# A change to a kernel

A Trainium2 kernel in raw Bass for eight cores. Each change is traced through the code before it is run; then its result is given, and at the end why.

## The inputs

From the reference program:

~~~python
kernel_name = 'mk_flamingo_gated_d1_seqx_r4_6cda47'
~~~

The reference program's inputs, by name, type and shape, before any split over the cores:

~~~text
x: float32 [16, 256, 512]
ctx_2048: float32 [16, 256, 512]
g_xattn: float32 [1]
g_ffn: float32 [1]
L0_xattn_time_decay: float32 [512]
L0_xattn_time_first: float32 [512]
L0_ffn_gate_w: float32 [8, 512]
L0_ffn_wd: float32 [8, 128, 512]
L0_ffn_bd: float32 [8, 128]
L0_ffn_wu: float32 [8, 512, 128]
L0_ffn_bu: float32 [8, 512]
L0_ffn_ws_d: float32 [128, 512]
L0_ffn_bs_d: float32 [128]
L0_ffn_ws_u: float32 [512, 128]
L0_ffn_bs_u: float32 [512]
~~~

## The kernel

This version passes the check below.

~~~python
import numpy as np
import concourse.bass as bass
from concourse import mybir
from contextlib import ExitStack
B, T, C = 16, 256, 512
NE, BOT = 8, 128
P = 128
CORES = 8
ROWS = B * T // CORES
NT = ROWS // P
TILES_PER_SEQ = T // P
NC = C // P
NH = NE + 1
NG, PER_G = 3, 3
GROUP_H = PER_G * BOT
GROUP = [NE + GROUP_H, GROUP_H, GROUP_H]
GROUP_AT = [0, NC * GROUP[0], NC * (GROUP[0] + GROUP[1])]
WD_COLS = NC * sum(GROUP)
SLOT = P + 1
KB = 64
SPLIT_UP = 3
Y_AFTER, NORM_AFTER = [6, 5, 5], [9, 8, 8]
EPS = 1e-5
O_ID = 0
O_TD = O_ID + P
O_TF = O_TD + NC
O_GX = O_TF + NC
O_IOTA = O_GX + 2
N_SMALL = O_IOTA + NE
def build(nc, x, ctx, smalls, bias_up, bias_down, w_down, w_up, out):
    F32, F32R, U32 = mybir.dt.float32, mybir.dt.float32r, mybir.dt.uint32
    ACT = mybir.ActivationFunctionType
    ALU = mybir.AluOpType
    EXP_TANH, LN_EXP, GELU_TANH = "exp_and_others", "natural_log_exp_and_others", "gelu_and_others"
    x_d = x.rearrange("(t p) c -> t p c", p=P)
    ctx_d = ctx.rearrange("(t p) c -> t p c", p=P)
    out_d = out.rearrange("(t p) c -> t p c", p=P)
    stack = ExitStack()
    with stack:
        def sb(name, shape, dt=F32):
            return stack.enter_context(nc.sbuf_tensor(name, shape, dt))
        def ps(name, shape):
            return stack.enter_context(nc.psum_tensor(name, shape, F32))
        def sem(name):
            return stack.enter_context(nc.semaphore(name))
        wd_raw = sb("wd_raw", [P, WD_COLS])
        wu_raw = sb("wu_raw", [P, NH, C])
        wd_hi = sb("wd_hi", [P, WD_COLS], F32R)
        wd_lo = sb("wd_lo", [P, WD_COLS], F32R)
        wu_hi = sb("wu_hi", [P, NH, C], F32R)
        wu_lo = sb("wu_lo", [P, NH, C], F32R)
        bu_raw = sb("bu_raw", [KB, C])
        bu = sb("bu", [P, C], F32R)
        bd_raw = sb("bd_raw", [NH, BOT])
        bd_hi, bd_lo = sb("bd_hi", [NH, BOT], F32R), sb("bd_lo", [NH, BOT], F32R)
        bd = sb("bd", [P, sum(GROUP)], F32R)
        pm = sb("pm", [P, P], F32R)
        sm = sb("sm", [P, N_SMALL])
        xs = sb("xs", [P, NT, C])
        pk = sb("pk", [P, NT, C])
        cv = sb("cv", [P, NT, C])
        nd = sb("nd", [P, 2, NC, 2, SLOT])
        decay_row = sb("decay_row", [P, NC, 2, SLOT])
        recip = sb("recip", [P, 2, NC, P])
        normed = sb("normed", [P, C])
        n_hi = sb("n_hi", [P, NC, P], F32R)
        n_lo = sb("n_lo", [P, NC, P], F32R)
        act_h = sb("act_h", [P, NG, PER_G, BOT])
        h_all = sb("h_all", [P, NH, P])
        h_hi = sb("h_hi", [P, NH, P], F32R)
        h_lo = sb("h_lo", [P, NH, P], F32R)
        combT = sb("combT", [P, P], F32R)
        rate, decay = sb("rate", [P, NC]), sb("decay", [P, NC])
        s_old, s_new = sb("s_old", [P, NC]), sb("s_new", [P, NC])
        th2, tg = sb("th2", [P, 2]), sb("tg", [P, 2])
        mhalf = sb("mhalf", [P, 1])
        bn1, mv1 = sb("bn1", [P, NT, 6]), sb("mv1", [P, NT, 2])
        ve1, rs1, nm1 = sb("ve1", [P, NT]), sb("rs1", [P, NT]), sb("nm1", [P, NT])
        bn2, mv2 = sb("bn2", [P, NT, 6]), sb("mv2", [P, NT, 2])
        ve2, rs2 = sb("ve2", [P, NT]), sb("rs2", [P, NT])
        lg, top = sb("lg", [P, NT, NE]), sb("top", [P, NT, 8])
        topi = sb("topi", [P, NT, 8], U32)
        gap, th = sb("gap", [P, NT]), sb("th", [P, NT])
        first, both = sb("first", [P, NT, NE]), sb("both", [P, NT, 2, NE])
        share = sb("share", [P, NT, NH])
        parts = sb("parts", [P, NT, 2, KB // 2], F32R)
        front_ps = ps("front_ps", [P, NC, 2, P])
        down_ps = ps("down_ps", [P, NG, C])
        hT_ps = ps("hT_ps", [P, 2, C])
        up_ps = ps("up_ps", [P, C])
        ident = sm[:, O_ID:O_ID + P]
        iota = sm[:, O_IOTA:O_IOTA + NE]
        def wd_at(w, g, c):
            at = GROUP_AT[g] + c * GROUP[g]
            return w[:, at:at + GROUP[g]]
        def wd_pair(w, g, half):
            at, n = GROUP_AT[g] + 2 * half * GROUP[g], 2 * GROUP[g]
            return w[:, at:at + n]
        def group_bias(g):
            at = sum(GROUP[:g])
            return bd[:, at:at + GROUP[g]]
        HALVES, WHOLE = [(0, 2), (2, NC)], [(0, NC)]
        PARTS = [HALVES] + [WHOLE] * (NT - 1)
        CUTS = [HALVES] * NT
        def count_to(of, t, part=-1):
            before = sum(len(q) for q in of[:t])
            return before + (len(of[t]) if part < 0 else part + 1)
        def parts_to(t, part=-1):
            return count_to(PARTS, t, part)
        def cuts_to(t, part=-1):
            return count_to(CUTS, t, part)
        def low_to(t, g):
            return NG * (t - SPLIT_UP) + g + 1
        small_in, bu_in, bd_in = sem("small_in"), sem("bu_in"), sem("bd_in")
        x_in = [sem(f"x_in{t}") for t in range(NT)]
        ctx_in = [sem(f"ctx_in{t}") for t in range(NT)]
        wd_in = [sem(f"wd_in{g}") for g in range(NG)]
        wu_in = [sem(f"wu_in{g}") for g in range(NG)]
        out_done = [sem(f"out_done{t}") for t in range(NT)]
        wd_hi_done, wd_lo_done = [sem(f"wd_hi_done{g}") for g in range(NG)], sem("wd_lo_done")
        wd_neg_done, wd_sum_done = sem("wd_neg_done"), sem("wd_sum_done")
        wu_hi_done, wu_neg_done = sem("wu_hi_done"), sem("wu_neg_done")
        wu_lo_done = [sem(f"wu_lo_done{g}") for g in range(NG)]
        bu_zero, bu_hi_done, bu_done = sem("bu_zero"), sem("bu_hi_done"), sem("bu_done")
        bd_zero, bd_hi_done, bd_lo_done, bd_done = sem("bd_zero"), sem("bd_hi_done"), sem("bd_lo_done"), sem("bd_done")
        pm_done, comb_zero, parts_zero = sem("pm_done"), sem("comb_zero"), sem("parts_zero")
        u_split, tanh_done, tg_done = sem("u_split"), sem("tanh_done"), sem("tg_done")
        decay_step, scales_done, decay_row_done = sem("decay_step"), sem("scales_done"), sem("decay_row_done")
        row_zero = sem("row_zero")
        mhalf_done, share0_done = sem("mhalf_done"), sem("share0_done")
        bn1_done, mv1_done, ve1_done = sem("bn1_done"), sem("mv1_done"), sem("ve1_done")
        rs1_done, nm1_done = sem("rs1_done"), sem("nm1_done")
        p_done, pT_half = sem("p_done"), sem("pT_half")
        pv_done, pT_done = sem("pv_done"), sem("pT_done")
        sc_done, carry_done, scan_done, nd_done = sem("sc_done"), sem("carry_done"), sem("scan_done"), sem("nd_done")
        ln_done, r0_done, dr_done, r1_done = sem("ln_done"), sem("r0_done"), sem("dr_done"), sem("r1_done")
        y_done, yT_done, x1_done = sem("y_done"), sem("yT_done"), sem("x1_done")
        bn2_done, mv2_done, ve2_done = sem("bn2_done"), sem("mv2_done"), sem("ve2_done")
        rs2_done = sem("rs2_done")
        norm_done, normT_done = sem("norm_done"), sem("normT_done")
        n_hi_done, n_lo_done = sem("n_hi_done"), sem("n_lo_done")
        down_done, gate_step, th_done = sem("down_done"), sem("gate_step"), sem("th_done")
        parts_step, combT_sb = sem("parts_step"), sem("combT_sb")
        gelu_done, hT_done = sem("gelu_done"), sem("hT_done")
        scale_done, scale_act_done = sem("scale_done"), sem("scale_act_done")
        h_out_done, h_lo_done = sem("h_out_done"), sem("h_lo_done")
        up_done, fin_done = sem("up_done"), sem("fin_done")
        GS = 8
        block = stack.enter_context(nc.Block())
        @block.sync
        def _(sp):
            def load_x(t):
                sp.dma_start(xs[:, t, :], x_d[t]).then_inc(x_in[t], 16)
            def load_ctx(t):
                sp.dma_start(cv[:, t, :], ctx_d[t]).then_inc(ctx_in[t], 16)
            def load_down(g):
                at = slice(GROUP_AT[g], GROUP_AT[g] + NC * GROUP[g])
                sp.dma_start(wd_raw[:, at], w_down[:, at]).then_inc(wd_in[g], 16)
            def load_up(g):
                at = slice(PER_G * g, PER_G * (g + 1))
                sp.dma_start(wu_raw[:, at, :].rearrange("p n c -> p (n c)"),
                             w_up[:, PER_G * g * C:PER_G * (g + 1) * C]).then_inc(wu_in[g], 16)
            load_x(0)
            load_ctx(0)
            load_x(1)
            load_ctx(1)
            sp.dma_start(bd_raw[:, :], bias_down).then_inc(bd_in, 16)
            load_down(0)
            load_x(2)
            load_down(2)
            load_down(1)
            sp.dma_start(bu_raw[:, :], bias_up).then_inc(bu_in, 16)
            load_ctx(2)
            load_up(0)
            load_up(1)
            sp.wait_ge(down_done, NG)
            load_up(2)
            load_x(3)
            load_ctx(3)
            for t in range(NT):
                sp.wait_ge(fin_done, t + 1)
                sp.dma_start(out_d[t], xs[:, t, :]).then_inc(out_done[t], 16)
            for t in range(NT):
                sp.wait_ge(out_done[t], 16)
        @block.tensor
        def _(pe):
            def keep_warm(n):
                for _ in range(n):
                    nc.tensor.matmul(up_ps[:, 0:P], ident, ident, start=True, stop=True)
            def front_part(t, half, k):
                src = (cv, pk)[k]
                for c in (2 * half, 2 * half + 1):
                    last = nc.tensor.transpose(front_ps[:, c, k, :], src[:, t, c * P:(c + 1) * P], ident)
                return last
            def transpose_first():
                for half in range(2):
                    pe.wait_ge(p_done, half + 1)
                    front_part(0, half, 1)
                    pe.wait_ge(pv_done, half + 1)
                    front_part(0, half, 0).then_inc(pT_done, 1)
            def transpose_front(t):
                pe.wait_ge(pv_done, parts_to(t))
                for half in range(2):
                    pe.wait_ge(nd_done, NC * (t - 1) + 2 * half + 2)
                    front_part(t, half, 1)
                    front_part(t, half, 0).then_inc(pT_done, 1)
            def transpose_y(t):
                if t >= 1:
                    pe.wait_ge(gelu_done, NG * (t - 1) + 2)
                for part, (a, b) in enumerate(CUTS[t]):
                    pe.wait_ge(y_done, cuts_to(t, part))
                    for c in range(a, b):
                        last = nc.tensor.transpose(down_ps[:, 1, c * P:(c + 1) * P], nd[:, t % 2, c, 0, 0:P], ident)
                last.then_inc(yT_done, 1)
            def transpose_normed(t):
                pe.wait_ge(norm_done, t + 1)
                if t >= 1:
                    pe.wait_ge(gelu_done, NG * (t - 1) + 3)
                for c in range(NC):
                    last = nc.tensor.transpose(down_ps[:, 2, c * P:(c + 1) * P], normed[:, c * P:(c + 1) * P], ident)
                last.then_inc(normT_done, 1)
            def add_bias(g):
                nc.tensor.matmul(down_ps[:, g, 0:GROUP[g]], pm[:, :], group_bias(g), start=False, stop=True) \
                    .then_inc(down_done, 1)
            def down_high(t, g):
                acc = down_ps[:, g, 0:GROUP[g]]
                if t >= 1:
                    pe.wait_ge(gelu_done, NG * (t - 1) + g + 1)
                if g == 0 and t >= 1:
                    pe.wait_ge(gate_step, GS * (t - 1) + 1)
                if g == 1:
                    pe.wait_ge(x1_done, t + 1)
                if g == 2:
                    pe.wait_ge(n_lo_done, t + 1)
                if t == 0:
                    pe.wait_ge(wd_hi_done[g], 2)
                for c in range(NC):
                    pe.wait_ge(n_hi_done, parts_to(t, c // 2 if len(PARTS[t]) > 1 else 0))
                    nc.tensor.matmul(acc, n_hi[:, c, :], wd_at(wd_hi, g, c), start=(c == 0), stop=False)
            def down_low(t, g):
                acc = down_ps[:, g, 0:GROUP[g]]
                pe.wait_ge(n_lo_done, t + 1)
                for c in range(NC):
                    nc.tensor.matmul(acc, n_lo[:, c, :], wd_at(wd_hi, g, c), start=False, stop=False)
                for c in range(NC):
                    if g == NG - 1 and c == NC // 2:
                        transpose_h(t, 0)
                    if t == 0 and g < NG - 1:
                        pe.wait_ge(wd_lo_done, NC * g + c + 1)
                    elif t == 0 and c == 0:
                        pe.wait_ge(wd_sum_done, 16)
                    nc.tensor.matmul(acc, n_hi[:, c, :], wd_at(wd_lo, g, c), start=False, stop=False)
                if t == 0 and g == 0:
                    pe.wait_ge(bd_done, 32)
                    pe.wait_ge(pm_done, 2)
                add_bias(g)
            def transpose_h(t, g):
                j = NG * t + g
                if (t, g) == (0, 1):
                    pe.wait_ge(scale_act_done, 1)
                else:
                    pe.wait_ge(scale_done, j + 1 if j < 1 else j)
                if j >= 2:
                    pe.wait_ge(h_out_done, j - 1)
                    if (j - 2) // NG >= SPLIT_UP:
                        pe.wait_ge(h_lo_done, low_to((j - 2) // NG, (j - 2) % NG))
                for i in range(PER_G):
                    last = nc.tensor.transpose(hT_ps[:, j % 2, i * P:(i + 1) * P], act_h[:, g, i, :], ident)
                last.then_inc(hT_done, 1)
            def transpose_shares(t):
                pe.wait_ge(parts_step, 2 * t + 2)
                pe.wait_ge(h_out_done, NG * t + 1)
                if t >= SPLIT_UP:
                    pe.wait_ge(h_lo_done, low_to(t, 0))
                nc.tensor.transpose(hT_ps[0:KB, t % 2, GROUP_H:GROUP_H + P],
                                    parts[:, t, :, :].rearrange("p k e -> p (k e)").bitcast(F32),
                                    ident)
            def add_shares(t):
                pe.wait_ge(combT_sb, t + 1)
                if t == 0:
                    pe.wait_ge(bu_done, 1)
                nc.tensor.matmul(up_ps[:, :], combT[:, :], bu[:, :], start=False, stop=False)
            def up_plain(t, i):
                g = i // PER_G
                pe.wait_ge(h_out_done, NG * t + g + 1)
                if i == 0 and t >= 1:
                    pe.wait_ge(fin_done, t)
                if t == 0:
                    pe.wait_ge(wu_in[g], 16)
                if i == NH - 1:
                    add_shares(t)
                mm = nc.tensor.matmul(up_ps[:, :], h_all[:, i, :], wu_raw[:, i, :], start=(i == 0), stop=(i == NH - 1))
                if i % PER_G == PER_G - 1:
                    mm.then_inc(up_done, 1)
            def up(t, g):
                j = NG * t + g
                if g == 0:
                    pe.wait_ge(fin_done, t)
                pe.wait_ge(h_out_done, j + 1)
                at = range(PER_G * g, PER_G * (g + 1))
                if t == SPLIT_UP:
                    pe.wait_ge(wu_hi_done, PER_G * (g + 1))
                for i in at:
                    nc.tensor.matmul(up_ps[:, :], h_hi[:, i, :], wu_hi[:, i, :], start=(i == 0), stop=False)
                pe.wait_ge(h_lo_done, low_to(t, g))
                for i in at:
                    nc.tensor.matmul(up_ps[:, :], h_lo[:, i, :], wu_hi[:, i, :], start=False, stop=False)
                if g == NG - 1:
                    add_shares(t)
                if t == SPLIT_UP:
                    pe.wait_ge(wu_lo_done[g], 16)
                for i in at:
                    last = nc.tensor.matmul(up_ps[:, :], h_hi[:, i, :], wu_lo[:, i, :], start=False,
                                            stop=(i == NH - 1))
                last.then_inc(up_done, 1)
            pe.wait_ge(small_in, 16)
            keep_warm(8)
            transpose_first()
            keep_warm(26)
            transpose_y(0)
            keep_warm(13)
            transpose_normed(0)
            keep_warm(2)
            down_high(0, 0)
            down_high(0, 1)
            down_low(0, 0)
            transpose_front(1)
            down_low(0, 1)
            down_high(0, 2)
            down_low(0, 2)
            transpose_h(0, 1)
            for t in range(NT):
                if t >= 1:
                    for g in range(NG):
                        down_high(t, g)
                        down_low(t, g)
                    transpose_h(t, 1)
                if t < SPLIT_UP:
                    for i in range(PER_G):
                        up_plain(t, i)
                    transpose_shares(t)
                    transpose_h(t, 2)
                    for i in range(3, Y_AFTER[t]):
                        up_plain(t, i)
                    transpose_y(t + 1)
                    up_plain(t, Y_AFTER[t])
                    if t + 2 < NT:
                        transpose_front(t + 2)
                    for i in range(Y_AFTER[t] + 1, NORM_AFTER[t]):
                        up_plain(t, i)
                    transpose_normed(t + 1)
                    for i in range(NORM_AFTER[t], NH):
                        up_plain(t, i)
                else:
                    up(t, 0)
                    transpose_shares(t)
                    transpose_h(t, 2)
                    up(t, 1)
                    up(t, 2)
        @block.scalar
        def _(act):
            def exp_k(t):
                act.wait_ge(nm1_done, t + 1)
                for a, b in PARTS[t]:
                    nc.scalar.activation(pk[:, t, a * P:b * P], xs[:, t, a * P:b * P], ACT.Exp,
                                         bias=nm1[:, t:t + 1], scale=rs1[:, t:t + 1]).then_inc(p_done, 1)
            def decay_rows(half):
                at = slice(2 * half, 2 * half + 2)
                nc.scalar.activation(decay_row[:, at, :, 1:SLOT],
                                     decay[:, at].unsqueeze(2).unsqueeze(3).to_broadcast([P, 2, 2, P]),
                                     ACT.Copy).then_inc(decay_row_done, 1)
            def scan_copy(t, half):
                if t >= 2:
                    act.wait_ge(y_done, cuts_to(t - 2))
                    act.wait_ge(carry_done, t)
                act.wait_ge(pT_done, 2 * t + half + 1)
                for c in (2 * half, 2 * half + 1):
                    nc.scalar.activation(nd[:, t % 2, c, :, 1:SLOT], front_ps[:, c, :, :],
                                         ACT.Copy, scale=s_old[:, c:c + 1]).then_inc(sc_done, 1)
            def reciprocals(t, part):
                a, b = CUTS[t][part]
                act.wait_ge(nd_done, NC * t + b)
                if t >= 2:
                    act.wait_ge(y_done, cuts_to(t - 2))
                nc.scalar.activation(recip[:, t % 2, a:b, :], nd[:, t % 2, a:b, 1, 0:P], ACT.Ln).then_inc(ln_done, 1)
                act.wait_ge(ln_done, cuts_to(t, part))
                nc.scalar.activation(recip[:, t % 2, a:b, :], recip[:, t % 2, a:b, :], ACT.Exp,
                                     scale=-1.0).then_inc(r0_done, 1)
            def norm_hi(t):
                act.wait_ge(normT_done, t + 1)
                if t >= 1:
                    act.wait_ge(down_done, NG * t)
                for a, b in PARTS[t]:
                    nc.scalar.activation(n_hi[:, a:b, :].rearrange("p c n -> p (c n)"),
                                         down_ps[:, 2, a * P:b * P], ACT.Copy).then_inc(n_hi_done, 1)
            def gelu(t, g):
                j = NG * t + g
                act.wait_ge(down_done, j + 1)
                if t >= 1:
                    act.wait_ge(hT_done, j - NG + 1)
                if g == 0:
                    act.wait_ge(gate_step, GS * t + 1)
                at = GROUP[g] - GROUP_H
                nc.scalar.activation(act_h[:, g, :, :].rearrange("p i b -> p (i b)"), down_ps[:, g, at:at + GROUP_H],
                                     ACT.Gelu).then_inc(gelu_done, 1)
            def gate_tanh(t):
                act.wait_ge(gate_step, GS * t + 3)
                nc.scalar.activation(th[:, t:t + 1], gap[:, t:t + 1], ACT.Tanh, scale=-0.5).then_inc(th_done, 1)
            def h_out(t, g):
                j = NG * t + g
                act.wait_ge(hT_done, j + 1)
                to = h_all if t < SPLIT_UP else h_hi
                if t not in (0, SPLIT_UP):
                    act.wait_ge(up_done, j - NG + 1)
                nc.scalar.activation(to[:, PER_G * g:PER_G * (g + 1), :].rearrange("p i n -> p (i n)"),
                                     hT_ps[:, j % 2, 0:GROUP_H], ACT.Copy).then_inc(h_out_done, 1)
            def shares_copy(t):
                act.wait_ge(hT_done, NG * t + NG)
                if t >= 1:
                    act.wait_ge(up_done, NG * t)
                else:
                    act.wait_ge(comb_zero, 1)
                nc.scalar.activation(combT[0:KB, :], hT_ps[0:KB, t % 2, GROUP_H:GROUP_H + P],
                                     ACT.Copy).then_inc(combT_sb, 1)
            def down_high(g, half):
                act.wait_ge(wd_in[g], 16)
                nc.scalar.activation(wd_pair(wd_hi, g, half), wd_pair(wd_raw, g, half),
                                     ACT.Copy).then_inc(wd_hi_done[g], 1)
            def down_negate(g, half):
                nc.scalar.activation(wd_pair(wd_lo, g, half), wd_pair(wd_raw, g, half),
                                     ACT.Copy, scale=-1.0).then_inc(wd_neg_done, 1)
            def scale_h(t, g):
                j = NG * t + g
                act.wait_ge(gelu_done, j + 1)
                act.wait_ge(gate_step, GS * t + GS)
                for i in range(PER_G):
                    e = PER_G * g + i
                    last = nc.scalar.activation(act_h[:, g, i, :], act_h[:, g, i, :], ACT.Copy,
                                                scale=share[:, t, e:e + 1])
                last.then_inc(scale_act_done, 1)
            def up_high(i):
                act.wait_ge(wu_in[i // PER_G], 16)
                nc.scalar.activation(wu_hi[:, i, :], wu_raw[:, i, :], ACT.Copy).then_inc(wu_hi_done, 1)
            def up_negate(i):
                act.wait_ge(wu_in[i // PER_G], 16)
                nc.scalar.activation(wu_lo[:, i, :], wu_raw[:, i, :], ACT.Copy, scale=-1.0).then_inc(wu_neg_done, 1)
            nc.scalar.dma_start(sm[:, :], smalls).then_inc(small_in, 16)
            nc.scalar.preload_act_table_set(EXP_TANH)
            act.wait_ge(small_in, 16)
            nc.scalar.activation(th2[:, :], sm[:, O_GX:O_GX + 2], ACT.Tanh).then_inc(tanh_done, 1)
            nc.scalar.preload_act_table_set(LN_EXP)
            nc.scalar.activation(rate[:, :], sm[:, O_TD:O_TD + NC], ACT.Exp).then_inc(decay_step, 1)
            act.wait_ge(decay_step, 1)
            nc.scalar.activation(decay[:, :], rate[:, :], ACT.Exp, scale=-1.0).then_inc(decay_step, 1)
            exp_k(0)
            act.wait_ge(u_split, 2)
            nc.scalar.activation(s_old[:, :], s_old[:, :], ACT.Exp, scale=-1.0).then_inc(scales_done, 1)
            nc.scalar.activation(s_new[:, :], s_new[:, :], ACT.Exp).then_inc(scales_done, 1)
            act.wait_ge(decay_step, 2)
            decay_rows(0)
            act.wait_ge(scales_done, 1)
            scan_copy(0, 0)
            scan_copy(0, 1)
            decay_rows(1)
            act.wait_ge(bd_in, 16)
            nc.scalar.activation(bd_hi[:, :], bd_raw[:, :], ACT.Copy).then_inc(bd_hi_done, 1)
            reciprocals(0, 0)
            down_high(0, 0)
            reciprocals(0, 1)
            down_high(0, 1)
            down_high(2, 0)
            down_negate(2, 0)
            down_high(2, 1)
            down_negate(2, 1)
            down_high(1, 0)
            norm_hi(0)
            down_high(1, 1)
            exp_k(1)
            nc.scalar.preload_act_table_set(GELU_TANH)
            act.wait_ge(bu_in, 16)
            act.wait_ge(bu_zero, 1)
            nc.scalar.activation(bu[0:KB, :], bu_raw[:, :], ACT.Copy).then_inc(bu_hi_done, 1)
            scan_copy(1, 0)
            scan_copy(1, 1)
            gelu(0, 0)
            gate_tanh(0)
            gelu(0, 1)
            scale_h(0, 1)
            h_out(0, 0)
            gelu(0, 2)
            nc.scalar.preload_act_table_set(LN_EXP)
            h_out(0, 1)
            reciprocals(1, 0)
            reciprocals(1, 1)
            exp_k(2)
            nc.scalar.preload_act_table_set(GELU_TANH)
            shares_copy(0)
            h_out(0, 2)
            scan_copy(2, 0)
            scan_copy(2, 1)
            norm_hi(1)
            gelu(1, 0)
            gate_tanh(1)
            gelu(1, 1)
            up_high(0)
            h_out(1, 0)
            gelu(1, 2)
            nc.scalar.preload_act_table_set(LN_EXP)
            h_out(1, 1)
            reciprocals(2, 0)
            reciprocals(2, 1)
            exp_k(3)
            nc.scalar.preload_act_table_set(GELU_TANH)
            shares_copy(1)
            h_out(1, 2)
            up_negate(0)
            scan_copy(3, 0)
            scan_copy(3, 1)
            norm_hi(2)
            up_high(1)
            up_negate(1)
            up_high(2)
            gelu(2, 0)
            gate_tanh(2)
            up_negate(2)
            gelu(2, 1)
            up_high(3)
            h_out(2, 0)
            gelu(2, 2)
            nc.scalar.preload_act_table_set(LN_EXP)
            h_out(2, 1)
            reciprocals(3, 0)
            reciprocals(3, 1)
            nc.scalar.preload_act_table_set(GELU_TANH)
            up_negate(3)
            shares_copy(2)
            h_out(2, 2)
            up_high(4)
            up_negate(4)
            up_high(5)
            up_negate(5)
            norm_hi(3)
            for i in range(6, NH):
                up_high(i)
            for i in range(6, NH):
                up_negate(i)
            gelu(3, 0)
            gate_tanh(3)
            gelu(3, 1)
            h_out(3, 0)
            gelu(3, 2)
            h_out(3, 1)
            shares_copy(3)
            h_out(3, 2)
        @block.vector
        def _(dve):
            V = nc.vector
            def measure1(t):
                dve.wait_ge(x_in[t], 16)
                V.bn_stats(bn1[:, t, :], xs[:, t, :]).then_inc(bn1_done, 1)
            def merge1(t):
                dve.wait_ge(bn1_done, t + 1)
                V.bn_aggr(mv1[:, t, :], bn1[:, t, :]).then_inc(mv1_done, 1)
                dve.wait_ge(mv1_done, t + 1)
                V.tensor_scalar(ve1[:, t:t + 1], mv1[:, t, 1:2], EPS, None, ALU.add).then_inc(ve1_done, 1)
            def shift1(t):
                dve.wait_ge(rs1_done, t + 1)
                V.scalar_tensor_tensor(nm1[:, t:t + 1], mv1[:, t, 0:1], -1.0, rs1[:, t:t + 1], ALU.mult,
                                       ALU.mult).then_inc(nm1_done, 1)
            def weigh_ctx(t):
                dve.wait_ge(ctx_in[t], 16)
                for part, (a, b) in enumerate(PARTS[t]):
                    at = slice(a * P, b * P)
                    dve.wait_ge(p_done, parts_to(t, part))
                    V.tensor_tensor(cv[:, t, at], cv[:, t, at], pk[:, t, at], ALU.mult).then_inc(pv_done, 1)
            def carry(t):
                before = nd[:, t % 2, :, :, 0:1]
                if t >= 2:
                    dve.wait_ge(y_done, cuts_to(t - 2))
                if t % TILES_PER_SEQ == 0:
                    V.memset(before, 0.0).then_inc(carry_done, 1)
                else:
                    dve.wait_ge(scan_done, 2 * t)
                    V.tensor_copy(before, nd[:, (t - 1) % 2, :, :, P:SLOT]).then_inc(carry_done, 1)
            def scan(t, half):
                at = slice(2 * half, 2 * half + 2)
                dve.wait_ge(sc_done, NC * t + 2 * half + 2)
                dve.wait_ge(carry_done, t + 1)
                if t == 0:
                    dve.wait_ge(row_zero, 1)
                    dve.wait_ge(decay_row_done, half + 1)
                row = nd[:, t % 2, at, :, :].rearrange("p c k s -> p (c k s)")
                V.tensor_tensor_scan(row, decay_row[:, at, :, :].rearrange("p c k s -> p (c k s)"), row, 0.0,
                                     ALU.mult, ALU.add).then_inc(scan_done, 1)
            def present(t, half):
                dve.wait_ge(scan_done, 2 * t + half + 1)
                if t == 0:
                    dve.wait_ge(scales_done, 2)
                for c in (2 * half, 2 * half + 1):
                    V.scalar_tensor_tensor(nd[:, t % 2, c, :, 0:P], front_ps[:, c, :, :],
                                           s_new[:, c:c + 1], nd[:, t % 2, c, :, 0:P], ALU.mult,
                                           ALU.add).then_inc(nd_done, 1)
            def quotient(t, part):
                a, b = CUTS[t][part]
                r = recip[:, t % 2, a:b, :]
                num, den = nd[:, t % 2, a:b, 0, 0:P], nd[:, t % 2, a:b, 1, 0:P]
                dve.wait_ge(r0_done, cuts_to(t, part))
                V.tensor_tensor(den, den, r, ALU.mult).then_inc(dr_done, 1)
                dve.wait_ge(dr_done, cuts_to(t, part))
                V.scalar_tensor_tensor(r, den, 2.0, r, ALU.subtract, ALU.mult).then_inc(r1_done, 1)
                dve.wait_ge(r1_done, cuts_to(t, part))
                V.tensor_tensor(num, num, r, ALU.mult).then_inc(y_done, 1)
            def residual(t):
                dve.wait_ge(yT_done, t + 1)
                if t == 0:
                    dve.wait_ge(tg_done, 2)
                V.scalar_tensor_tensor(xs[:, t, :], down_ps[:, 1, :], tg[:, 0:1], xs[:, t, :], ALU.mult,
                                       ALU.add).then_inc(x1_done, 1)
            def stats2(t):
                dve.wait_ge(x1_done, t + 1)
                V.bn_stats(bn2[:, t, :], xs[:, t, :]).then_inc(bn2_done, 1)
                dve.wait_ge(bn2_done, t + 1)
                V.bn_aggr(mv2[:, t, :], bn2[:, t, :]).then_inc(mv2_done, 1)
                dve.wait_ge(mv2_done, t + 1)
                V.tensor_scalar(ve2[:, t:t + 1], mv2[:, t, 1:2], EPS, None, ALU.add).then_inc(ve2_done, 1)
            def norm(t):
                dve.wait_ge(rs2_done, t + 1)
                if t >= 1:
                    dve.wait_ge(normT_done, t)
                V.tensor_scalar(normed[:, :], xs[:, t, :], mv2[:, t, 0:1], rs2[:, t:t + 1], ALU.subtract,
                                ALU.mult).then_inc(norm_done, 1)
            def norm_lo(t):
                dve.wait_ge(n_hi_done, parts_to(t))
                if t >= 1:
                    dve.wait_ge(down_done, NG * t)
                V.tensor_tensor(n_lo[:, :, :].rearrange("p c n -> p (c n)"), down_ps[:, 2, :],
                                n_hi[:, :, :].rearrange("p c n -> p (c n)").bitcast(F32),
                                ALU.subtract).then_inc(n_lo_done, 1)
            def routing(t):
                base = GS * t
                dve.wait_ge(down_done, NG * t + 1)
                V.tensor_copy(lg[:, t, :], down_ps[:, 0, 0:NE]).then_inc(gate_step, 1)
                dve.wait_ge(gate_step, base + 1)
                V.max(top[:, t, :], lg[:, t, :]).then_inc(gate_step, 1)
                dve.wait_ge(gate_step, base + 2)
                V.tensor_tensor(gap[:, t:t + 1], top[:, t, 0:1], top[:, t, 1:2], ALU.subtract).then_inc(gate_step, 1)
                V.max_index(topi[:, t, :], top[:, t, :], lg[:, t, :]).then_inc(gate_step, 1)
                dve.wait_ge(gate_step, base + 4)
                V.tensor_scalar(first[:, t, :], iota, topi[:, t, 0:1], None, ALU.is_equal).then_inc(gate_step, 1)
                dve.wait_ge(gate_step, base + 5)
                V.scalar_tensor_tensor(both[:, t, 0, :], iota, topi[:, t, 1:2], first[:, t, :], ALU.is_equal,
                                       ALU.add).then_inc(gate_step, 1)
                V.scalar_tensor_tensor(both[:, t, 1, :], iota, topi[:, t, 1:2], first[:, t, :], ALU.is_equal,
                                       ALU.subtract).then_inc(gate_step, 1)
            def shares(t):
                dve.wait_ge(th_done, t + 1)
                dve.wait_ge(gate_step, GS * t + 7)
                V.scalar_tensor_tensor(share[:, t, 1:NH], both[:, t, 1, :], th[:, t:t + 1], both[:, t, 0, :], ALU.mult,
                                       ALU.add).then_inc(gate_step, 1)
            def down_low(g, c):
                dve.wait_ge(wd_hi_done[g], c // 2 + 1)
                V.tensor_tensor(wd_at(wd_lo, g, c), wd_at(wd_raw, g, c), wd_at(wd_hi, g, c).bitcast(F32),
                                ALU.subtract).then_inc(wd_lo_done, 1)
            def scale(t, g):
                j = NG * t + g
                dve.wait_ge(gelu_done, j + 1)
                if g == 0:
                    dve.wait_ge(gate_step, GS * t + GS)
                    if t == 0:
                        dve.wait_ge(share0_done, 1)
                V.tensor_tensor(act_h[:, g, :, :], act_h[:, g, :, :],
                                share[:, t, PER_G * g:PER_G * (g + 1)].unsqueeze(2).to_broadcast([P, PER_G, BOT]),
                                ALU.mult).then_inc(scale_done, 1)
            def h_low(t, g):
                j = NG * t + g
                at = slice(PER_G * g, PER_G * (g + 1))
                dve.wait_ge(h_out_done, j + 1)
                V.tensor_tensor(h_lo[:, at, :].rearrange("p i n -> p (i n)"), hT_ps[:, j % 2, 0:GROUP_H],
                                h_hi[:, at, :].rearrange("p i n -> p (i n)").bitcast(F32),
                                ALU.subtract).then_inc(h_lo_done, 1)
            def finish(t):
                dve.wait_ge(up_done, NG * t + NG)
                V.scalar_tensor_tensor(xs[:, t, :], up_ps[:, :], tg[:, 1:2], xs[:, t, :], ALU.mult,
                                       ALU.add).then_inc(fin_done, 1)
            V.memset(bd[:, :].bitcast(F32), 0.0).then_inc(bd_zero, 1)
            V.memset(combT[:, :].bitcast(F32), 0.0).then_inc(comb_zero, 1)
            V.memset(bu[:, :].bitcast(F32), 0.0).then_inc(bu_zero, 1)
            carry(0)
            measure1(0)
            merge1(0)
            dve.wait_ge(small_in, 16)
            V.tensor_scalar(s_old[:, :], sm[:, O_TF:O_TF + NC], 0.0, None, ALU.max).then_inc(u_split, 1)
            V.tensor_scalar(s_new[:, :], sm[:, O_TF:O_TF + NC], 0.0, None, ALU.min).then_inc(u_split, 1)
            shift1(0)
            weigh_ctx(0)
            measure1(1)
            scan(0, 0)
            present(0, 0)
            scan(0, 1)
            present(0, 1)
            dve.wait_ge(tanh_done, 1)
            for k, f in enumerate((-1.0, 0.5)):
                V.tensor_scalar(tg[:, k:k + 1], th2[:, k:k + 1], f, None, ALU.mult).then_inc(tg_done, 1)
            quotient(0, 0)
            quotient(0, 1)
            measure1(2)
            residual(0)
            stats2(0)
            merge1(1)
            merge1(2)
            norm(0)
            shift1(1)
            down_low(0, 0)
            down_low(0, 1)
            norm_lo(0)
            weigh_ctx(1)
            down_low(0, 2)
            down_low(0, 3)
            for c in range(NC):
                down_low(1, c)
            routing(0)
            shares(0)
            scale(0, 0)
            carry(1)
            scan(1, 0)
            present(1, 0)
            shift1(2)
            scan(1, 1)
            present(1, 1)
            scale(0, 2)
            quotient(1, 0)
            quotient(1, 1)
            weigh_ctx(2)
            residual(1)
            stats2(1)
            norm(1)
            carry(2)
            scan(2, 0)
            norm_lo(1)
            present(2, 0)
            measure1(3)
            merge1(3)
            routing(1)
            shares(1)
            scale(1, 0)
            finish(0)
            scan(2, 1)
            scale(1, 1)
            present(2, 1)
            shift1(3)
            scale(1, 2)
            quotient(2, 0)
            quotient(2, 1)
            weigh_ctx(3)
            residual(2)
            stats2(2)
            norm(2)
            carry(3)
            scan(3, 0)
            norm_lo(2)
            present(3, 0)
            routing(2)
            shares(2)
            scale(2, 0)
            finish(1)
            scan(3, 1)
            scale(2, 1)
            present(3, 1)
            scale(2, 2)
            quotient(3, 0)
            quotient(3, 1)
            residual(3)
            stats2(3)
            norm(3)
            norm_lo(3)
            finish(2)
            routing(3)
            shares(3)
            scale(3, 0)
            scale(3, 1)
            h_low(3, 0)
            scale(3, 2)
            h_low(3, 1)
            h_low(3, 2)
            finish(3)
        @block.gpsimd
        def _(pool):
            Q = nc.gpsimd
            def rstd1(t):
                pool.wait_ge(ve1_done, t + 1)
                Q.tensor_tensor(rs1[:, t:t + 1], ve1[:, t:t + 1], mhalf[:, :], ALU.pow).then_inc(rs1_done, 1)
            def rstd2(t):
                pool.wait_ge(ve2_done, t + 1)
                Q.tensor_tensor(rs2[:, t:t + 1], ve2[:, t:t + 1], mhalf[:, :], ALU.pow).then_inc(rs2_done, 1)
            def place_bias(k, half, ready):
                pool.wait_ge(ready, 1)
                Q.dma_start(bd[k:k + 1, NE:].rearrange("o (n b) -> o n b", b=BOT).bitcast(F32),
                            half[:, :].bitcast(F32)).then_inc(bd_done, 16)
            def share_parts(t):
                pool.wait_ge(gate_step, GS * t + GS)
                high = parts[:, t, :, 0:NH]
                Q.tensor_copy(high, share[:, t, :].unsqueeze(1).to_broadcast([P, 2, NH])).then_inc(parts_step, 1)
                pool.wait_ge(parts_step, 2 * t + 1)
                Q.tensor_tensor(parts[:, t, 0, NH:2 * NH], share[:, t, :], parts[:, t, 0, 0:NH].bitcast(F32),
                                ALU.subtract).then_inc(parts_step, 1)
            def up_residue(g):
                at = slice(PER_G * g, PER_G * (g + 1))
                raw, lo = (w[:, at, :].rearrange("p n c -> p (n c)") for w in (wu_raw, wu_lo))
                pool.wait_ge(wu_hi_done, PER_G * (g + 1))
                pool.wait_ge(wu_neg_done, PER_G * (g + 1))
                Q.dma_start(lo, raw, accum_op=ALU.add).then_inc(wu_lo_done[g], 16)
            Q.memset(mhalf[:, :], -0.5).then_inc(mhalf_done, 1)
            Q.memset(decay_row[:, :, :, 0:1], 0.0).then_inc(row_zero, 1)
            Q.memset(pm[:, :].bitcast(F32), 0.0).then_inc(pm_done, 1)
            Q.memset(parts[:, :, :, :].bitcast(F32), 0.0).then_inc(parts_zero, 1)
            Q.memset(share[:, :, 0], 2.0).then_inc(share0_done, 1)
            pool.wait_ge(pm_done, 1)
            Q.memset(pm[0:2, :].bitcast(F32), 1.0).then_inc(pm_done, 1)
            pool.wait_ge(mhalf_done, 1)
            rstd1(0)
            pool.wait_ge(bd_hi_done, 1)
            Q.tensor_tensor(bd_lo[:, :], bd_raw[:, :], bd_hi[:, :].bitcast(F32), ALU.subtract).then_inc(bd_lo_done, 1)
            pool.wait_ge(bd_zero, 1)
            place_bias(0, bd_hi, bd_hi_done)
            place_bias(1, bd_lo, bd_lo_done)
            rstd2(0)
            rstd1(1)
            rstd1(2)
            pool.wait_ge(wd_neg_done, 2)
            at = slice(GROUP_AT[NG - 1], GROUP_AT[NG - 1] + NC * GROUP[NG - 1])
            Q.dma_start(wd_lo[:, at], wd_raw[:, at], accum_op=ALU.add).then_inc(wd_sum_done, 16)
            pool.wait_ge(parts_zero, 1)
            pool.wait_ge(share0_done, 1)
            share_parts(0)
            pool.wait_ge(bu_hi_done, 1)
            pool.wait_ge(parts_step, 2)
            pool.wait_ge(pv_done, parts_to(2))
            Q.tensor_tensor(bu[KB // 2:KB, :], bu_raw[KB // 2:KB, :], bu[KB // 2:KB, :].bitcast(F32),
                            ALU.subtract).then_inc(bu_done, 1)
            pool.wait_ge(bu_done, 1)
            rstd2(1)
            rstd1(3)
            share_parts(1)
            rstd2(2)
            share_parts(2)
            up_residue(0)
            rstd2(3)
            up_residue(1)
            up_residue(2)
            share_parts(3)
def kernel(x, ctx_2048, g_xattn, g_ffn, L0_xattn_time_decay, L0_xattn_time_first, L0_ffn_gate_w, L0_ffn_wd,
           L0_ffn_bd, L0_ffn_wu, L0_ffn_bu, L0_ffn_ws_d, L0_ffn_bs_d, L0_ffn_ws_u, L0_ffn_bs_u):
    import concourse.bacc as bacc
    from concourse.bass_utils import run_bass_kernel_spmd
    def a(v):
        return np.asarray(v)
    rows = np.concatenate([a(L0_ffn_gate_w), a(L0_ffn_ws_d), a(L0_ffn_wd).reshape(NE * BOT, C)])
    cols = rows.reshape(-1, NC, P).transpose(2, 1, 0)
    at = np.cumsum([0] + GROUP)
    w_down = np.concatenate([cols[:, :, at[g]:at[g + 1]].reshape(P, -1) for g in range(NG)], axis=1)
    wu_all = np.concatenate([a(L0_ffn_ws_u)[None], a(L0_ffn_wu)])
    w_up = np.ascontiguousarray(wu_all.transpose(2, 0, 1).reshape(P, NH * C))
    smalls = np.zeros((P, N_SMALL), np.float32)
    smalls[:, O_ID:O_ID + P] = np.eye(P, dtype=np.float32)
    smalls[:, O_TD:O_TD + NC] = a(L0_xattn_time_decay).reshape(NC, P).T
    smalls[:, O_TF:O_TF + NC] = a(L0_xattn_time_first).reshape(NC, P).T
    smalls[:, O_GX:O_GX + 1] = a(g_xattn)
    smalls[:, O_GX + 1:O_GX + 2] = a(g_ffn)
    smalls[:, O_IOTA:O_IOTA + NE] = np.arange(NE, dtype=np.float32)
    b_up = np.concatenate([a(L0_ffn_bs_u)[None], a(L0_ffn_bu)])
    bias_up = np.zeros((KB, C), np.float32)
    bias_up[0:NH], bias_up[NH:2 * NH], bias_up[KB // 2:KB // 2 + NH] = b_up, b_up, b_up
    bias_down = np.ascontiguousarray(np.concatenate([a(L0_ffn_bs_d)[None], a(L0_ffn_bd)]))
    nc = bacc.Bacc("TRN2", target_bir_lowering=False, num_devices=CORES)
    shared = {"smalls": smalls, "bias_up": bias_up, "bias_down": bias_down, "w_down": w_down, "w_up": w_up}
    x_rows, ctx_rows = a(x).reshape(CORES, ROWS, C), a(ctx_2048).reshape(CORES, ROWS, C)
    per_core = [{"x": np.ascontiguousarray(x_rows[k]), "ctx": np.ascontiguousarray(ctx_rows[k]), **shared}
                for k in range(CORES)]
    aps = [nc.dram_tensor(name, v.shape, mybir.dt.from_np(v.dtype), kind="ExternalInput").ap()
           for name, v in per_core[0].items()]
    out = nc.dram_tensor("out", (ROWS, C), mybir.dt.float32, kind="ExternalOutput").ap()
    build(nc, *aps, out)
    r = run_bass_kernel_spmd(nc, per_core, core_ids=list(range(CORES)))
    return np.concatenate([r.results[k]["out"] for k in range(CORES)]).reshape(B, T, C)
~~~

## The check

Each version is built for the chip and then run in the instruction-level simulator with its race detector on. The run must end, and the outputs must be finite and agree with the reference within bounds. A version can fail by a data race, a semaphore race, a deadlock, NaN or inf, wrong values, a read of memory that it has not written, or a refusal by the build. The simulator fills memory that was never written with NaN and refuses most reads of bytes that still belong to an earlier tile.

## Change 1, to the kernel above

~~~diff
--- before.py
+++ after.py
@@ -76,7 +76,7 @@
         mhalf = sb("mhalf", [P, 1])
         bn1, mv1 = sb("bn1", [P, NT, 6]), sb("mv1", [P, NT, 2])
         ve1, rs1, nm1 = sb("ve1", [P, NT]), sb("rs1", [P, NT]), sb("nm1", [P, NT])
-        bn2, mv2 = sb("bn2", [P, NT, 6]), sb("mv2", [P, NT, 2])
+        bn2, mv2 = sb("bn2", [P, NT, 2, 6]), sb("mv2", [P, NT, 2])
         ve2, rs2 = sb("ve2", [P, NT]), sb("rs2", [P, NT])
         lg, top = sb("lg", [P, NT, NE]), sb("top", [P, NT, 8])
         topi = sb("topi", [P, NT, 8], U32)
@@ -211,14 +211,17 @@
                     pe.wait_ge(y_done, cuts_to(t, part))
                     for c in range(a, b):
                         last = nc.tensor.transpose(down_ps[:, 1, c * P:(c + 1) * P], nd[:, t % 2, c, 0, 0:P], ident)
-                last.then_inc(yT_done, 1)
+                    if part + 1 >= len(CUTS[t]) - len(PARTS[t]) + 1:
+                        last.then_inc(yT_done, 1)
             def transpose_normed(t):
-                pe.wait_ge(norm_done, t + 1)
                 if t >= 1:
                     pe.wait_ge(gelu_done, NG * (t - 1) + 3)
-                for c in range(NC):
-                    last = nc.tensor.transpose(down_ps[:, 2, c * P:(c + 1) * P], normed[:, c * P:(c + 1) * P], ident)
-                last.then_inc(normT_done, 1)
+                for part, (a, b) in enumerate(PARTS[t]):
+                    pe.wait_ge(norm_done, parts_to(t, part))
+                    for c in range(a, b):
+                        last = nc.tensor.transpose(down_ps[:, 2, c * P:(c + 1) * P], normed[:, c * P:(c + 1) * P],
+                                                   ident)
+                    last.then_inc(normT_done, 1)
             def add_bias(g):
                 nc.tensor.matmul(down_ps[:, g, 0:GROUP[g]], pm[:, :], group_bias(g), start=False, stop=True) \
                     .then_inc(down_done, 1)
@@ -229,7 +232,7 @@
                 if g == 0 and t >= 1:
                     pe.wait_ge(gate_step, GS * (t - 1) + 1)
                 if g == 1:
-                    pe.wait_ge(x1_done, t + 1)
+                    pe.wait_ge(x1_done, parts_to(t))
                 if g == 2:
                     pe.wait_ge(n_lo_done, t + 1)
                 if t == 0:
@@ -387,10 +390,10 @@
                 nc.scalar.activation(recip[:, t % 2, a:b, :], recip[:, t % 2, a:b, :], ACT.Exp,
                                      scale=-1.0).then_inc(r0_done, 1)
             def norm_hi(t):
-                act.wait_ge(normT_done, t + 1)
                 if t >= 1:
                     act.wait_ge(down_done, NG * t)
-                for a, b in PARTS[t]:
+                for part, (a, b) in enumerate(PARTS[t]):
+                    act.wait_ge(normT_done, parts_to(t, part))
                     nc.scalar.activation(n_hi[:, a:b, :].rearrange("p c n -> p (c n)"),
                                          down_ps[:, 2, a * P:b * P], ACT.Copy).then_inc(n_hi_done, 1)
             def gelu(t, g):
@@ -610,25 +613,35 @@
                 V.scalar_tensor_tensor(r, den, 2.0, r, ALU.subtract, ALU.mult).then_inc(r1_done, 1)
                 dve.wait_ge(r1_done, cuts_to(t, part))
                 V.tensor_tensor(num, num, r, ALU.mult).then_inc(y_done, 1)
-            def residual(t):
-                dve.wait_ge(yT_done, t + 1)
+            def residual(t, part):
+                a, b = PARTS[t][part]
+                at = slice(a * P, b * P)
+                dve.wait_ge(yT_done, parts_to(t, part))
                 if t == 0:
                     dve.wait_ge(tg_done, 2)
-                V.scalar_tensor_tensor(xs[:, t, :], down_ps[:, 1, :], tg[:, 0:1], xs[:, t, :], ALU.mult,
+                V.scalar_tensor_tensor(xs[:, t, at], down_ps[:, 1, at], tg[:, 0:1], xs[:, t, at], ALU.mult,
                                        ALU.add).then_inc(x1_done, 1)
-            def stats2(t):
-                dve.wait_ge(x1_done, t + 1)
-                V.bn_stats(bn2[:, t, :], xs[:, t, :]).then_inc(bn2_done, 1)
-                dve.wait_ge(bn2_done, t + 1)
-                V.bn_aggr(mv2[:, t, :], bn2[:, t, :]).then_inc(mv2_done, 1)
+            def measure2(t, part):
+                a, b = PARTS[t][part]
+                dve.wait_ge(x1_done, parts_to(t, part))
+                V.bn_stats(bn2[:, t, part, :], xs[:, t, a * P:b * P]).then_inc(bn2_done, 1)
+            def merge2(t):
+                dve.wait_ge(bn2_done, parts_to(t))
+                V.bn_aggr(mv2[:, t, :], bn2[:, t, 0:len(PARTS[t]), :].rearrange("p k s -> p (k s)")) \
+                    .then_inc(mv2_done, 1)
                 dve.wait_ge(mv2_done, t + 1)
                 V.tensor_scalar(ve2[:, t:t + 1], mv2[:, t, 1:2], EPS, None, ALU.add).then_inc(ve2_done, 1)
+            def stats2(t):
+                measure2(t, 0)
+                merge2(t)
             def norm(t):
                 dve.wait_ge(rs2_done, t + 1)
                 if t >= 1:
-                    dve.wait_ge(normT_done, t)
-                V.tensor_scalar(normed[:, :], xs[:, t, :], mv2[:, t, 0:1], rs2[:, t:t + 1], ALU.subtract,
-                                ALU.mult).then_inc(norm_done, 1)
+                    dve.wait_ge(normT_done, parts_to(t - 1))
+                for a, b in PARTS[t]:
+                    at = slice(a * P, b * P)
+                    V.tensor_scalar(normed[:, at], xs[:, t, at], mv2[:, t, 0:1], rs2[:, t:t + 1], ALU.subtract,
+                                    ALU.mult).then_inc(norm_done, 1)
             def norm_lo(t):
                 dve.wait_ge(n_hi_done, parts_to(t))
                 if t >= 1:
@@ -703,10 +716,13 @@
                 V.tensor_scalar(tg[:, k:k + 1], th2[:, k:k + 1], f, None, ALU.mult).then_inc(tg_done, 1)
             quotient(0, 0)
             quotient(0, 1)
+            residual(0, 0)
+            measure2(0, 0)
+            residual(0, 1)
+            measure2(0, 1)
+            merge2(0)
+            merge1(1)
             measure1(2)
-            residual(0)
-            stats2(0)
-            merge1(1)
             merge1(2)
             norm(0)
             shift1(1)
@@ -731,7 +747,7 @@
             quotient(1, 0)
             quotient(1, 1)
             weigh_ctx(2)
-            residual(1)
+            residual(1, 0)
             stats2(1)
             norm(1)
             carry(2)
@@ -752,7 +768,7 @@
             quotient(2, 0)
             quotient(2, 1)
             weigh_ctx(3)
-            residual(2)
+            residual(2, 0)
             stats2(2)
             norm(2)
             carry(3)
@@ -769,7 +785,7 @@
             scale(2, 2)
             quotient(3, 0)
             quotient(3, 1)
-            residual(3)
+            residual(3, 0)
             stats2(3)
             norm(3)
             norm_lo(3)
~~~

### Trace

**Step 1. The hunks in order.**
- `bn2` grows from [P, 4, 6] to [P, 4, 2, 6], 96 bytes more per partition.
- `transpose_y`: `yT_done` may now rise after each cut of PSUM tensor `down_ps[:, 1]`.
- `transpose_normed`: loops over `PARTS[t]`, waiting on `norm_done` and raising `normT_done` per part, into `down_ps[:, 2]`.
- `down_high` on the tensor engine: for g == 1 the `x1_done` wait becomes `parts_to(t)`.
- `norm_hi`: the `normT_done` wait moves inside the part loop.
- `residual`, `measure2`, `merge2`, `stats2`, `norm`: split by part; they touch `xs`, `bn2`, `mv2`, `normed`, `x1_done`, `bn2_done`, `norm_done`.
- Vector order for t = 0: two residual/measure pairs, `merge2(0)`, `merge1(1)`, `measure1(2)`, `merge1(2)`.
- Later calls become `residual(t, 0)`.

**Step 2. Do the new counts agree?** `PARTS` has lengths 2, 1, 1, 1, so `parts_to(0, 0)` = 1 and `parts_to(t)` = 2, 3, 4, 5. `CUTS` has length 2 for every t.

In `transpose_y(0)` the test `part + 1 >= 2 - 2 + 1` holds for parts 0 and 1, giving `yT_done` 1 and 2. For t = 1 the test is `part + 1 >= 2`, so only part 1 increments, giving 3; t = 3 ends at 5. `residual(t, part)` waits 1, 2, then 3, 4, 5. These match.

`norm` raises `norm_done` to 2, 3, 4, 5, and `transpose_normed` waits 1, 2, then 3, 4, 5. `normT_done` follows the same series; `norm_hi` and `norm`'s `parts_to(t - 1)` use it. `x1_done` reaches 2 after `residual(0, 1)`, which is what `down_high(0, 1)` asks. `bn2_done` reaches 2 before `merge2(0)`. No stale `t + 1` wait on these counters remains. Each counter has one incrementing engine, so no semaphore race appears.

**Step 3. Can the new order stall?** On the vector queue, `quotient(0, 1)` raises `y_done` to 2 before either residual. The tensor engine therefore completes both cuts without anything later from the vector engine. `merge2(0)` supplies `ve2_done` 1 for `rstd2(0)` on GpSimd. `merge1(1)` needs `bn1_done` 2, supplied by `measure1(0)` and `measure1(1)`. `merge1(2)` needs 3, supplied by `measure1(2)` just before it. `rstd2(0)` precedes `rstd1(1)` and `rstd1(2)` on GpSimd, and `norm(0)` needs only `rs2_done` 1. The chain ends, so no deadlock is found.

**Step 4. Are the split statistics right?** For t = 0 `measure2` writes six values per 256-column half, into `bn2[:, 0, 0, :]` and `bn2[:, 0, 1, :]`; `bn_aggr` reads 12 adjacent values of equal-sized halves. For t >= 1 the slice `0:1` reads only six values, all written, so the unwritten second slot is never read. `merge2` waits for `bn2_done`, so the same-engine read is ordered. The Trainium skill does not say how the aggregation combines groups, but these are complete records of equal counts, and no reason for wrong values shows in the code.

`measure2(0, 0)` reads `xs` columns 0 to 255 after `x1_done` 1, which only `residual(0, 0)` can give. `residual(0, 1)` writes columns 256 to 511, disjoint.

**Step 5. Does `residual(0, 0)` share a PSUM bank with an active writer?** `down_ps` is [P, 3, 512] fp32; `down_ps[:, 1]` is 2048 bytes per partition, one bank. Cut 0 writes columns 0 to 255 and cut 1 writes 256 to 511 of that same bank, on all four partition quadrants.

Tensor side: wait `y_done` 1, two transposes, `yT_done` 1; wait `y_done` 2, two transposes, `yT_done` 2. Vector side: `quotient(0, 0)`, `quotient(0, 1)` raising `y_done` to 2, then `residual(0, 0)`, whose wait is only `yT_done` >= 1, reading `down_ps[:, 1, 0:256]`.

Is there an edge from the second pair of transposes to that read? Only `yT_done` 2 would be one, and it is waited for by `residual(0, 1)`, afterwards. Is there an edge from the read to the transposes? Their wait is `y_done` 2, raised before the read; `x1_done` is not waited for until `down_high(0, 1)`. Neither order exists.

The columns are disjoint, but the Trainium skill's PSUM page says a tensor-engine write and a vector-engine access to one bank and quadrant at once collide even at different addresses, and that the hardware does not arbitrate. Guarding must be by bank and quadrant.

**Step 6. Is the overlap merely theoretical?** By the time `quotient(0, 1)` runs its three operations, cut 0's transposes can long have finished, since `y_done` 1 came earlier. So `yT_done` 1 is normally met already. The completion of the last multiply then releases cut 1's transposes and the vector engine's next instruction at about the same moment. `tg_done` is satisfied too, because the `tg` operations precede the quotients. Two accesses start together on bank 1: the overlap is the expected schedule. In the previous text the residual waited until all four transposes were done.

**Step 7. Does the same happen with `normed`?** `transpose_normed(0)` writes `down_ps[:, 2, 0:256]`, raises `normT_done` to 1, waits for `norm_done` 2, and writes columns 256 to 511 of the same bank. `norm_hi(0)` part 0 on the scalar engine waits only for `normT_done` 1 and reads columns 0 to 255. Nothing orders that read with the second pair of transposes. This is a second bank conflict, tensor write against scalar read, though the scalar engine may arrive late because of its weight splits.

`norm_lo(0)` waits for `n_hi_done` 2, hence after both scalar reads and both transposes. For t >= 1 there is one part, and these bank accesses stay in sequence.

**Step 8. Other places.** `front_ps` puts channels 0, 1 in one bank and 2, 3 in the next, so its half-wise handshake has no such sharing; it is unchanged. `normed` is rewritten only after `parts_to(t - 1)` transposes, so its SBUF reuse is closed. `down_high(0, 1)` overwrites bank 1 after both residuals through `x1_done` 2. Operands remain legal: the residual has one PSUM input and one SBUF tensor input.

**Step 9. Weighing.** Counting, statistics and progress hold. The new pipelining by half bank leaves `residual(0, 0)` reading bank 1 while the tensor engine writes its other half, with no semaphore in either direction; `norm_hi(0)` repeats this in bank 2 later. Disjoint columns would keep the values right if only addresses were compared, which is the remaining way to a pass. The forecast is a data race by PSUM bank conflict, met first at `residual(0, 0)`.

Verdict before the run: it fails with a data race (chance of passing: 10 in 100).

### Result

The version failed with a data race.

~~~text
PsumBankConflict: PSUM bank conflict (core 0): PE WRITE(down_ps) and the earlier DVE READ(down_ps) both use PSUM bank 3, partitions 0-31, and nothing orders them: the earlier instruction is DVE instruction #28 and engine PE is only synchronized with DVE instructions through #27.
Prior Instruction I-985 : DVE TensorScalarPtr wait:S[tg_done]>=2 out=[dt.float32@xs_set:[[2048, 128], [1, 256]]] in=[dt.float32@down_ps_set+512:[[1536, 128], [1, 256]], dt.float32@tg_set:[[2, 128], [1, 1]], dt.float32@xs_set:[[2048, 128], [1, 256]]] op0=AluOpType.mult reverse0=False op1=AluOpType.add reverse1=False apply_transpose=False is_tensor_scalar_addr=False is_scalar_tensor_tensor=True is_tensor_tensor_scan=False negate_second_output=False  update:S[x1_done]++1
Current Instruction I-134 :  PE Matmult wait:S[y_done]>=2 out=[dt.float32@down_ps_set+768:[[1536, 128], [1, 128]]] in=[dt.float32@sm_set:[[146, 128], [1, 128]], dt.float32@nd_set+516:[[2064, 128], [1, 128]]] start_tensor_calc=True stop_tensor_calc=True is_transpose=True tile_size=(128, 128) tile_position=(0, 0) 
~~~

## Trying a fix

Step 5 found it: DVE instruction #28 is `residual(0, 0)`, waiting only for `yT_done` 1; PE's `I-134`, released by `y_done` 2, writes the other half of bank 3. Step 7's `norm_hi(0)` repeats it. Both readers must wait for all parts; PSUM has no spare bank for splitting.

~~~diff
--- before.py
+++ after.py
@@ -394,5 +394,5 @@
                     act.wait_ge(down_done, NG * t)
                 for part, (a, b) in enumerate(PARTS[t]):
-                    act.wait_ge(normT_done, parts_to(t, part))
+                    act.wait_ge(normT_done, parts_to(t))
                     nc.scalar.activation(n_hi[:, a:b, :].rearrange("p c n -> p (c n)"),
                                          down_ps[:, 2, a * P:b * P], ACT.Copy).then_inc(n_hi_done, 1)
@@ -617,5 +617,5 @@
                 a, b = PARTS[t][part]
                 at = slice(a * P, b * P)
-                dve.wait_ge(yT_done, parts_to(t, part))
+                dve.wait_ge(yT_done, parts_to(t))
                 if t == 0:
                     dve.wait_ge(tg_done, 2)
~~~

For t = 0 both waits now ask for 2, so every transpose into the bank precedes its first reader; for later tiles the counts stay 3, 4, 5. `y_done` 2 and `norm_done` 2 are raised without either reader, so no cycle arises. The halves of the residual, statistics and normalisation remain. The remaining risk is a hidden fault, such as how `bn_aggr` merges two records, which looks small. Chance of passing: 90 in 100.

The patched version passed the check.

The pass confirms the waits and counts under the check; it was not run on a chip. `norm_hi`'s hunk was not tested alone. The patch cures the fault but gives up overlap: at t = 0 each first reader waits for both parts.

- "must wait" and "no spare bank" are too strong: eight banks are allocated, yet `hT_ps` is idle then.
- I-134 writes 128 of that half's 256 columns.
- "waiting only for `yT_done` 1" is false: `residual(0, 0)` also waits for `tg_done` 2.
- "without either reader" is false for `norm_done` 2, which needs `residual`.

## Why change 1 failed

The rule that decides the case is on the Trainium skill's PSUM page: accesses are kept apart by bank and quadrant, not by address. Before the change, one `yT_done` and one `normT_done`, each raised after all four transposes, protected these reads. A chip would be harmed when the two accesses overlap: the page reports error 1004 and wrong reads even at disjoint columns. No chip run is shown.

The trace in hindsight. The forecast was right, and step 5 decided it.

One phrase in step 5 is false: "whose wait is only `yT_done` >= 1". At t = 0 the residual also waits for `tg_done` 2. Step 6 supplies it, and it orders nothing against PE, because DVE itself raises it. The bank numbers in steps 6, 8 and 9 are also wrong as PSUM banks: "bank 1" and "bank 2" there are the indices of `down_ps[:, 1]` and `down_ps[:, 2]`, which lie in banks 3 and 4. The argument does not change.

Step 6's timing, with both sides released at about `y_done` 2, remains an estimate; the message shows missing order, not overlap.

Step 7's second conflict follows from the code, but no run reported it, since the failing run stopped at the first. The patched version orders that place too. Its pass also bears out step 4 on the split statistics, within the check's bounds.

To carry over. When a whole-bank PSUM handoff is split into column parts with a semaphore count per part, check whether the producer's next part can write that bank and quadrant while the consumer reads the first; disjoint columns do not separate them.
